# A change to a kernel

A Trainium2 kernel in raw Bass. Each change is traced through the code before it is run; then its result is given, and at the end why.

## The inputs

From the reference program:

~~~python
kernel_name = 'mk_prb_d1_jaxref_r8_e1c778'
~~~

The reference program's inputs, by name, type and shape:

~~~text
L0_attn_x: float32 [1, 1024, 256]
L0_attn_Wq: float32 [256, 256]
L0_attn_Wk: float32 [256, 256]
L0_attn_Wv: float32 [256, 256]
L0_attn_Wg: float32 [256, 16]
L0_attn_bg: float32 [16]
L0_attn_Wo: float32 [256, 256]
L0_attn_bo: float32 [256]
L0_ffn_W_q: float32 [256, 128]
L0_ffn_keys: float32 [2, 64, 64]
L0_ffn_down_embed: float32 [512, 256]
L0_ffn_up_embed: float32 [512, 256]
L0_ffn_gate_w: float32 [256, 1024]
L0_ffn_up_w: float32 [256, 1024]
L0_ffn_down_w: float32 [1024, 256]
~~~

## The kernel

This version passes the check below. Parts that the changes do not touch are left out, as marked.

~~~python
from contextlib import ExitStack
import concourse.bass as bass
from concourse import mybir
F32 = mybir.dt.float32
F32R = mybir.dt.float32r
BF16 = mybir.dt.bfloat16
U32 = mybir.dt.uint32
ALU = mybir.AluOpType
ACT = mybir.ActivationFunctionType
AX = mybir.AxisListType
P = 128
N_TOK = 1024
HID = 256
KC = HID // P
NT = N_TOK // P
NG = NT
HEADS = 16
D = HID // HEADS
E1 = D + 1
HG = 2
HPG = HEADS // HG
INTER = 1024
MC = INTER // P
NEXP = 512
EC = NEXP // P
NKEY = 64
TOPK = 8
NXI = NEXP // NKEY
EPS_DEN = 1e-6
EPS_LN = 1e-5
BETA_MIN, BETA_MAX = 0.8, 0.9995
MARK = -3.0e38
HALVES = 2
HT = N_TOK // HALVES
GPH = NG // HALVES
CPH = NT // HALVES
RANKED = 2
PIECES = 2 * MC + EC
HI, LO = 0, 1
PASSES = ((HI, HI), (HI, LO), (LO, HI))
CONST_PARTS = [("rankweight", TOPK), ("xno", NXI * TOPK), ("chunkcol", NT), ("ident", P), ("cos", NT * D), ("sin", NT * D),
               ("headrows", HG * P), ("causal", P), ("headblock", HPG * E1), ("keyno", NKEY * TOPK)]
def const_columns():
    at, out = 0, {}
    for name, n in CONST_PARTS:
        out[name] = (at, at + n)
        at += n
    return out, at
def build(nc, x, Wq, Wk, Wv, Wg, bg, Wo, bo, W_qr, keys, down_embed, up_embed, gate_w, up_w, down_w, consts, out):
# ... lines 50 to 53 left out
    def rows(w):
        return w.rearrange("(k p) n -> p k n", p=P)
    with ExitStack() as ctx:
        def sb(name, shape, dt=F32):
            return ctx.enter_context(nc.sbuf_tensor(name, shape, dt))
        def sem(name):
            return ctx.enter_context(nc.semaphore(name))
        bank = [ctx.enter_context(nc.psum_tensor(f"bank{i}", [P, 512], F32)) for i in range(8)]
# ... lines 62 to 70 left out
        early_p = act_p[:, :, :, :].rearrange("p s m n -> p s (m n)")
# ... lines 72 to 82 left out
        ROPES = 3
# ... lines 84 to 89 left out
        N_EARLY = KC * 2 * HID + KC * (HID + HEADS) + KC * P + 2 * 2 * NKEY
        early = sb("early", [P, N_EARLY])
        sc = early[:, 0:2048].rearrange("p (u s i n) -> p u s i n", u=2, s=2, i=4)
        WVG, WQR, KEYS, WQK = range(4)
        EARLY = ((KC, HID + HEADS), (KC, P), (2, 2 * NKEY), (KC, 2 * HID))
        def early_at(i):
            return sum(k * n for k, n in EARLY[:i])
        def early_w(i, part=None):
            k, n = EARLY[i]
            t = early if part is None else early_p[:, part]
            return t[:, early_at(i):early_at(i + 1)].rearrange("p (k n) -> p k n", k=k)
# ... lines 101 to 140 left out
        def con(name):
            a, b = cols[name]
            if b <= n_kept:
                return cst[:, a:b]
            if name == "ident":
                return yrank[:, 6:8, :].rearrange("p g n -> p (g n)")
            return recur[:, a - cols["cos"][0]:b - cols["cos"][0]] if b <= n_rope else brief[:, a - n_rope:b - n_rope]
        rdec = sb("rdec", [P, NT, HEADS])
        endcol = sb("endcol", [P, NT])
        enddec = sb("enddec", [P, HG, NT])
# ... lines 151 to 153 left out
        START = (4, 2)
        def steps(H, q):
            return [(H * CPH + cl, q - START[H] - 4 * cl) for cl in range(CPH)]
# ... lines 157 to 170 left out
        S = {n: sem(n) for n in names}
        block = ctx.enter_context(nc.Block())
        def group_cols(g, within=N_TOK):
            T, j = divmod(g % (2 * within // (2 * P)), 2)
            return slice(T * 2 * P + j, (T + 1) * 2 * P - 1 + j, 2)
        PLACES = PIECES + GPH
        def gate_place(u):
            return (u // MC) * PLACES + 2 * (u % MC)
        def h_place(v):
            return (v // EC) * PLACES + 2 * MC + v % EC
        def fin_place(g):
            return (g // GPH) * PLACES + PIECES + g % GPH
        def place_bank(n):
            return bank[3 + n] if n < 2 else bank[(n - 2) % 3]
        def wait_place_free(eng, n):
            if n < 5:
                return
            H, q = divmod(n - 3, PLACES)
            if q < 2 * MC and q % 2 == 0:
                eng.wait_ge(S["silu_ready"], H * MC + q // 2 + 1)
            elif q < 2 * MC:
                eng.wait_ge(S["mlp_ready"], H * MC + q // 2 + 1)
            elif q < PIECES:
                eng.wait_ge(S["h_ready"], H * EC + q - 2 * MC + 1)
            else:
                eng.wait_ge(S["fin_ready"], H * GPH + q - PIECES + 1)
        def stage_items():
            for w, dst in ((gate_w, gate_p), (up_w, up_p)):
                for k in range(KC):
                    yield w[k * P:(k + 1) * P, :], INTER, dst[:, :, k, :]
            for i in range(2):
                yield rows(down_w)[:, 4 * i:4 * i + 4, :], 1024, down_p[:, :, 4 * i:4 * i + 4, :].rearrange("p s m n -> p s (m n)")
            yield rows(up_embed), 1024, ue_p[:, :, :, :].rearrange("p s m n -> p s (m n)")
            yield rows(Wo), 512, wo_p[:, :, :, :].rearrange("p s m n -> p s (m n)")
        staged = list(stage_items())
        def wait_split(eng, w):
            eng.wait_ge(S[f"stage{w % 2}_lo"], w // 2 + 1)
        def split_weights(eng, ops, w):
            _src, n, dst = staged[w]
            eng.wait_ge(S["stage_hi"], w + 1)
            ops.tensor_tensor(dst[:, LO], stage[:, w % 2, 0:n], dst[:, HI].bitcast(F32), ALU.subtract).then_inc(S[f"stage{w % 2}_lo"], 1)
# ... lines 212 to 246 left out
        def tok_parts(c, unit, which):
            src = phi[:, c, which * HID + unit * P:which * HID + (unit + 1) * P].rearrange("p (h d) -> p h d", d=D)
            dst = qk_tok[:, which, unit * HPG:(unit + 1) * HPG, :, :]
            twice = src.unsqueeze(2).broadcast_to([P, HPG, 2, D])
            if which == 0:
                return twice, dst[:, :, 0:4:2, :], dst[:, :, 1:4:2, :]
            return twice, dst[:, :, 0:2, :], dst[:, :, 2:4, :]
        @block.gpsimd
        def _(pool):
# ... lines 256 to 262 left out
            def rotate(t):
                pool.wait_ge(S["ropeAB_ready"], 2 * t + 2)
                a, b = (z.rearrange("p (h s d) -> p h s d", s=2, d=D // 2) for z in (ropeA[:, t % ROPES], phi[:, t]))
                for s in range(2):
                    g.tensor_tensor(a[:, :, s, :], a[:, :, s, :], b[:, :, 1 - s, :], ALU.add).then_inc(S["rot_ready"], 1)
            def key_scale(t):
                pool.wait_ge(S["phi_ready"], t + 1)
                pool.wait_ge(S["rdec_ready"], 1)
                kk = phi[:, t, HID:2 * HID].rearrange("p (h d) -> p h d", d=D)
                g.tensor_tensor(kk, kk, rdec[:, t].unsqueeze(2).broadcast_to([P, HEADS, D]), ALU.mult).then_inc(S["kp_ready"], 1)
            def tok_lo(c, unit):
                pool.wait_ge(S["tok_hi"], 4 * c + 2 * unit + 2)
                for which in range(2):
                    twice, hi, lo = tok_parts(c, unit, which)
                    g.tensor_tensor(lo, twice, hi.bitcast(F32), ALU.subtract).then_inc(S["tok_lo"], 1)
            def act_lo(u):
                pool.wait_ge(S["act_hi"], u + 1)
                g.tensor_tensor(act_p[:, LO, u % MC, :], sil[:, u % 2], act_p[:, HI, u % MC, :].bitcast(F32), ALU.subtract).then_inc(S["act_lo"], 1)
            def pair_sums():
                for side in range(2):
                    pool.wait_ge(S["top_ready"], NG * side + NG)
                g.tensor_tensor(pair.rearrange("p g (a b) -> p g a b", b=TOPK),
                                top[:, 0].unsqueeze(3).broadcast_to([P, NG, TOPK, TOPK]),
                                top[:, 1].unsqueeze(2).broadcast_to([P, NG, TOPK, TOPK]), ALU.add).then_inc(S["pair_ready"], 1)
            def weight_exponents():
                pool.wait_ge(S["topi_ready"], 2 * NG)
                g.tensor_tensor(xw[:], route[:, 0, :, 0:NXI], top[:, 0, :, 0:1].broadcast_to([P, NG, NXI]), ALU.subtract).then_inc(S["wdif_ready"], 1)
                g.tensor_tensor(yw, yw, top[:, 1, :, 0:1].broadcast_to([P, NG, NKEY]), ALU.subtract).then_inc(S["wdif_ready"], 1)
            def pair_exponents():
                pool.wait_ge(S["marked_ready"], NG)
                g.tensor_tensor(pair, pair, pair8[:, :, 0:1].broadcast_to([P, NG, TOPK * TOPK]), ALU.subtract).then_inc(S["pdif_ready"], 1)
            def weigh_pairs():
                pool.wait_ge(S["chosen_ready"], 1)
                pool.wait_ge(S["pexp_ready"], 1)
                g.tensor_tensor(pair, pair, chosen, ALU.mult).then_inc(S["psel_ready"], 1)
                pool.wait_ge(S["xmatch_ready"], 1)
                pool.wait_ge(S["rowcount_ready"], 1)
                g.tensor_tensor(xmatch, xmatch, rowcount[:].unsqueeze(2).broadcast_to([P, NG, NXI, TOPK]), ALU.mult).then_inc(S["xmatchc_ready"], 1)
            def scale_xw():
                pool.wait_ge(S["xw_exp"], 1)
                pool.wait_ge(S["rtotal_ready"], 1)
                g.tensor_tensor(xw[:], xw[:], rtotal[:].unsqueeze(2).broadcast_to([P, NG, NXI]), ALU.mult).then_inc(S["xw_ready"], 1)
            def probabilities(q):
                b = q % GPH
                pool.wait_ge(S["prob0_ready"], q + 1)
                pool.wait_ge(S["yw_exp"], 1)
                g.tensor_tensor(prob[:, b], prob[:, b], yw[:, q].unsqueeze(1).broadcast_to([P, NXI, NKEY]), ALU.mult).then_inc(S["prob1_ready"], 1)
                pool.wait_ge(S["prob1_ready"], q + 1)
                pool.wait_ge(S["xw_ready"], 1)
                g.tensor_tensor(prob[:, b], prob[:, b], xw[:, q].unsqueeze(2).broadcast_to([P, NXI, NKEY]), ALU.mult).then_inc(S["prob_ready"], 1)
            pool.wait_ge(S["early_hi"], 1)
            at_v = slice(early_at(WVG), early_at(WVG + 1))
            g.tensor_tensor(early_p[:, LO, at_v], early[:, at_v], early_p[:, HI, at_v].bitcast(F32), ALU.subtract).then_inc(S["v_w_lo"], 1)
            split_weights(pool, g, 0)
            split_weights(pool, g, 2)
            pair_sums()
            weight_exponents()
            for t in range(NT):
                rotate(t)
                if t == 3:
                    pair_exponents()
                if t == 6:
                    key_scale(0)
            tok_lo(0, 0)
            tok_lo(0, 1)
            act_lo(0)
            key_scale(1)
            act_lo(1)
            for H in range(HALVES):
                for q in range(START[0] if H == 0 else 0, PIECES):
                    if q < 2 * MC and q % 2 == 1:
                        act_lo(H * MC + q // 2)
                    for c, step in steps(H, q):
                        if step == 0 and c + 2 < NT:
# ... lines 337 to 348 left out
                    if (H, q) in ((0, 15), (0, 19), (1, 1), (1, 3)):
                        T = 2 * H + (q % 15 >= 3)
                        pool.wait_ge(S[f"x_again{T}"], 16)
                        pool.wait_ge(S["bo_in"], 16)
                        g.tensor_tensor(fin[:, 2 * T:2 * T + 2], fin[:, 2 * T:2 * T + 2], bo_sb.unsqueeze(1).broadcast_to([P, 2, HID]), ALU.add).then_inc(S["xb_ready"], 1)
        @block.scalar
        def _(act):
            a = nc.scalar
            a.dma_start(con("ident"), consts[:, cols["ident"][0]:cols["ident"][1]]).then_inc(S["ident_in"], 16)
            def root(T):
                act.wait_ge(S["std_in"], T + 1)
                a.activation(std[:, 2 * T:2 * T + 2], std[:, 2 * T:2 * T + 2], ACT.Sqrt).then_inc(S["std_ready"], 1)
            root(0)
            act.wait_ge(S["ident_in"], 16)
            a.activation(identr[:], con("ident"), ACT.Copy).then_inc(S["identr_ready"], 1)
            root(1)
            root(2)
            def early_hi(i, j, when, count, event):
                act.wait_ge(S[when], count)
                at = slice(early_at(i), early_at(j))
                a.activation(early_p[:, HI, at], early[:, at], ACT.Copy).then_inc(S[event], 1)
            def xnT_hi(g):
                act.wait_ge(S["xnT_done"], g + 1)
                a.activation(xnT[:, HI, :, group_cols(g)], bank[g % 3][:, 0:2 * P].rearrange("p (k n) -> p k n", k=KC), ACT.Copy).then_inc(S["xnT_hi"], 1)
            def qrT_hi(half):
                act.wait_ge(S["qr_done"], half + 1)
                a.activation(qrT[:, HI, half * 512:half * 512 + 512], bank[3 + half][:], ACT.Copy).then_inc(S["qrT_hi"], 1)
            def copy_route(half):
                act.wait_ge(S["route_done"], half + 1)
                a.activation(route[:, half].rearrange("p g n -> p (g n)"), bank[(5, 3)[half]][:], ACT.Copy).then_inc(S["route_ready"], 1)
            def copy_v(t):
                act.wait_ge(S["v_done"], t + 1)
                b = bank[6 + t % 2]
                a.activation(v1[:, t, :, 0:D], b[:, 0:HID].rearrange("p (h d) -> p h d", d=D), ACT.Copy).then_inc(S["v_ready"], 1)
                a.activation(beta[:, t * HEADS:(t + 1) * HEADS], b[:, HID:HID + HEADS], ACT.Copy).then_inc(S["z_ready"], 1)
            def weights_hi(w):
                _src, n, dst = staged[w]
                act.wait_ge(S[f"stage{w % 2}_in"], 16 * (w // 2 + 1))
                a.activation(dst[:, HI], stage[:, w % 2, 0:n], ACT.Copy).then_inc(S["stage_hi"], 1)
            def tok_hi(c, unit):
                act.wait_ge(S["kp_ready"], c + 1)
                if c >= 1:
                    act.wait_ge(S["t_done"], 4 * (c - 1) + 2 * unit + 2)
                for which in range(2):
                    twice, hi, _lo = tok_parts(c, unit, which)
                    a.activation(hi, twice, ACT.Copy).then_inc(S["tok_hi"], 1)
            def silu(u):
                act.wait_ge(S["gate_done"], u + 1)
                if u >= 2:
                    act.wait_ge(S["act_lo"], u - 1)
                a.activation(sil[:, u % 2], place_bank(gate_place(u))[:], ACT.Silu).then_inc(S["silu_ready"], 1)
            def act_hi(u):
                act.wait_ge(S["mlp_ready"], u + 1)
                a.activation(act_p[:, HI, u % MC, :], sil[:, u % 2], ACT.Copy).then_inc(S["act_hi"], 1)
            xnT_hi(0)
            xnT_hi(1)
# ... lines 405 to 417 left out
            weights_hi(1)
            act.wait_ge(S["v1_ones"], 1)
            copy_v(0)
            copy_v(1)
# ... lines 422 to 430 left out
            for k in range(KC):
                act.wait_ge(S["deT_done"], k + 1)
                a.activation(deT[:, HI, k], bank[(4, 5)[k]][:], ACT.Copy).then_inc(S["deT_hi"], 1)
            act.wait_ge(S["zb_ready"], 1)
            a.activation(beta, beta, ACT.Exp, scale=-1.0).then_inc(S["zexp_ready"], 1)
            weights_hi(3)
            for t in range(NT):
                act.wait_ge(S["rot_ready"], 2 * t + 2)
                a.activation(phi[:, t], ropeA[:, t % ROPES], ACT.Relu).then_inc(S["feat_in"], 1)
                a.activation(ropeA[:, t % ROPES], ropeA[:, t % ROPES], ACT.Exp).then_inc(S["feat_in"], 1)
                if t == 2:
                    act.wait_ge(S["wdif_ready"], 2)
                    a.activation(xw[:], xw[:], ACT.Exp).then_inc(S["xw_exp"], 1)
                    a.activation(yw, yw, ACT.Exp).then_inc(S["yw_exp"], 1)
                if t == 5:
                    act.wait_ge(S["pdif_ready"], 1)
                    a.activation(pair, pair, ACT.Exp).then_inc(S["pexp_ready"], 1)
            tok_hi(0, 0)
            tok_hi(0, 1)
            silu(0)
            silu(1)
            act_hi(0)
            act_hi(1)
            def copy_round(c, r):
                act.wait_ge(S["t_done"], 4 * c + r + 1)
                if c >= 1:
                    act.wait_ge(S["s_done"], 4 * (c - 1) + 2 * (r // 2) + 2)
                if c == CPH and r == 0:
                    act.wait_ge(S["fin_done"], GPH)
                a.activation(qk4[:, r], bank[5][:].rearrange("p (w i n) -> p w i n", w=2, i=2), ACT.Copy).then_inc(S["t_ready_act"], 1)
            def copy_qT(c):
                act.wait_ge(S["qT_done"], c)
                a.activation(qT, bank[7][:, 0:HID].rearrange("p (k n) -> p k n", k=HG), ACT.Copy).then_inc(S["qT_ready"], 1)
            def yT_hi(c):
                act.wait_ge(S["yT_done"], c + 1)
                at = (c % CPH) * P
                a.activation(yT[:, HI, :, at:at + P], bank[7][:, 0:HID].rearrange("p (k n) -> p k n", k=HG), ACT.Copy).then_inc(S["yT_hi"], 1)
            def coef_hi(g):
                act.wait_ge(S["coefprod_ready"], g + 1)
                if g % GPH >= 2:
                    act.wait_ge(S["fin_done"], g - 1)
                a.activation(coef[:, g % 2, HI], hT[:, :, group_cols(g, HT)], ACT.Copy).then_inc(S["coef_hi"], 1)
            def attention(H, q):
                for c, step in steps(H, q):
                    if step == 0:
                        copy_round(c, 0)
                    if step == 2:
                        copy_round(c, 2)
                    if step == 4 and c >= 1:
                        copy_qT(c)
                    if step == 6:
                        yT_hi(c)
                for c, step in steps(H, q):
                    if step in (1, 3) and c + 1 < NT:
                        tok_hi(c + 1, step // 2)
            for H in range(HALVES):
                for q in range(START[0] if H == 0 else 0, PIECES):
                    if q < 2 * MC and q % 2 == 0:
                        silu(H * MC + q // 2)
                    elif q >= 2 * MC:
                        v = H * EC + q - 2 * MC
                        act.wait_ge(S["h_done"], v + 1)
                        if v == 0:
                            act.wait_ge(S["yrank_steps"], 4 * (NG // RANKED))
                        a.activation(hT[:, v % EC, :], place_bank(h_place(v))[:], ACT.Silu).then_inc(S["h_ready"], 1)
                    attention(H, q)
                    if q < 2 * MC and q % 2 == 1:
                        act_hi(H * MC + q // 2)
                    if H == 0 and q in (4, 6, 8, 10):
                        weights_hi(2 + q // 2)
                attention(H, PIECES)
                for i in range(GPH):
                    coef_hi(H * GPH + i)
                    attention(H, PIECES + i + 1)
        @block.tensor
        def _(pe):
            t_ = nc.tensor
            def product(out_, pairs_):
                n = len(pairs_) * len(PASSES)
                i = 0
                for lhs, rhs in pairs_:
                    for a, b in PASSES:
                        mm = t_.matmul(out_, lhs(a), rhs(b), start=i == 0, stop=i == n - 1)
                        i += 1
                return mm
            def gate_or_up(u, w_p, n, event):
                m, half = u % MC, u // MC
                if u == 0:
                    pe.wait_ge(S["xnT_lo"], NG)
                    for w in ((0, 1) if w_p is gate_p else (2, 3)):
                        wait_split(pe, w)
                wait_place_free(pe, n)
                product(place_bank(n)[:], [(lambda s, k=k: w_p[:, s, k, m * P:(m + 1) * P], lambda s, k=k: xnT[:, s, k, half * HT:(half + 1) * HT])
                                           for k in range(KC)]).then_inc(S[event], 1)
            PRELUDE = {t: (u, w_p, gate_place(u) + i, ("gate_done", "up_done")[i])
                       for t, (u, i, w_p) in zip((3, 4, 5, 6), ((0, 0, gate_p), (0, 1, up_p), (1, 0, gate_p), (1, 1, up_p)))}
            pe.wait_ge(S["identr_ready"], 1)
            def transpose_xn(g):
                pe.wait_ge(S["xn_ready"], g + 1)
                if g >= 3:
                    pe.wait_ge(S["xnT_lo"], g - 2)
                for k in range(KC):
                    mm = t_.transpose(bank[g % 3][:, k * P:(k + 1) * P], xn[:, g % 2, k * P:(k + 1) * P], ident)
                mm.then_inc(S["xnT_done"], 1)
            def queries(half):
                pe.wait_ge(S["route_w_lo"], 1)
                pe.wait_ge(S["xnT_lo"], 4 * half + 4)
                product(bank[3 + half][:], [(lambda s, k=k: early_w(WQR, s)[:, k, :], lambda s, k=k: xnT[:, s, k, half * 512:half * 512 + 512])
                                            for k in range(KC)]).then_inc(S["qr_done"], 1)
            def routing(half):
                pe.wait_ge(S["qrT_lo"], half + 1)
                for i in range(4):
                    c = (4 * half + i) * P
                    mm = product(bank[(5, 3)[half]][:, i * P:(i + 1) * P], [(lambda s: qrT[:, s, c:c + P], lambda s: early_w(KEYS, s)[:, half, :])])
                mm.then_inc(S["route_done"], 1)
            def v_and_z(t):
                if t == 0:
                    pe.wait_ge(S["v_w_lo"], 1)
                if t % 2 == 0:
                    pe.wait_ge(S["xnT_lo"], t + 2)
                if t >= 2:
                    pe.wait_ge(S["z_ready"], t - 1)
                product(bank[6 + t % 2][:, 0:HID + HEADS], [(lambda s, k=k: xnT[:, s, k, t * P:(t + 1) * P], lambda s, k=k: early_w(WVG, s)[:, k, :])
                                                            for k in range(KC)]).then_inc(S["v_done"], 1)
# ... lines 555 to 576 left out
            for t in range(NT):
                if t >= 2:
                    pe.wait_ge(S["ropeAB_ready"], 2 * (t - 1))
                product(bank[6 + t % 2][:], [(lambda s, k=k: xnT[:, s, k, t * P:(t + 1) * P], lambda s, k=k: early_w(WQK, s)[:, k, :])
                                             for k in range(KC)]).then_inc(S["qk_done"], 1)
                if t == 1:
                    pe.wait_ge(S["beta_ready"], 1)
                    pe.wait_ge(S["deT_lo"], KC)
                    t_.transpose(bank[5][:, 0:P], beta, ident).then_inc(S["betaT_done"], 1)
                if t in PRELUDE:
                    gate_or_up(*PRELUDE[t])
                if t == 4:
                    pe.wait_ge(S["rdecT_ready"], 1)
                    t_.transpose(bank[5][:, 0:P], decT, ident).then_inc(S["rdec_done"], 1)
                    pe.wait_ge(S["consts_in"], 48)
                    for hg in range(HG):
                        mm = t_.matmul(bank[5][:, P + hg * NT:P + (hg + 1) * NT], con("headrows")[:, hg * P:(hg + 1) * P], endcol[:], start=True, stop=True)
                    mm.then_inc(S["enddec_done"], 1)
            def down_embed_products(v):
                e, half = v % EC, v // EC
                n = h_place(v)
                wait_place_free(pe, n)
                if v == 0:
                    pe.wait_ge(S["deT_lo"], KC)
                product(place_bank(n)[:], [(lambda s, k=k: deT[:, s, k, e * P:(e + 1) * P], lambda s, k=k: xnT[:, s, k, half * HT:(half + 1) * HT])
                                           for k in range(KC)]).then_inc(S["h_done"], 1)
            def transpose_round(c, r):
                pe.wait_ge(S["tok_lo"], 4 * c + 2 * (r // 2) + 2)
                if c == 0 and r == 0:
                    pe.wait_ge(S["rdec_ready"], 1)
                    pe.wait_ge(S["enddec_ready"], 1)
                if r % 2 == 1:
                    pe.wait_ge(S["t_ready_act"], 2 * c + r // 2 + 1)
# ... lines 610 to 633 left out
            def chunk_update(c):
                if c == 0:
                    pe.wait_ge(S["ropeAB_ready"], 2 * NT)
                else:
                    pe.wait_ge(S["y_ready"], c)
                for hg in range(HG):
                    mm = t_.matmul(bank[6][:, hg * HPG * E1:(hg + 1) * HPG * E1], phi[:, c, HID + hg * P:HID + (hg + 1) * P],
                                   v1[:, c, hg * HPG:(hg + 1) * HPG, :].rearrange("p h e -> p (h e)"), start=True, stop=True)
                mm.then_inc(S["u_done"], 1)
            def q_transposes(c):
                pe.wait_ge(S["yT_lo"], c)
                if c >= 2:
                    pe.wait_ge(S["y_done"], c)
                for k in range(HG):
                    mm = t_.transpose(bank[7][:, k * P:(k + 1) * P], phi[:, c, k * P:(k + 1) * P], ident)
                mm.then_inc(S["qT_done"], 1)
            def y_transposes(c):
                pe.wait_ge(S["y_ready"], c + 1)
                if c >= 1:
                    pe.wait_ge(S["qT_ready"], c)
                for k in range(HG):
                    mm = t_.transpose(bank[7][:, k * P:(k + 1) * P], y[:, k * HPG:(k + 1) * HPG, :].rearrange("p h d -> p (h d)"), ident)
                mm.then_inc(S["yT_done"], 1)
# ... lines 657 to 674 left out
            def prob_transposes(g):
                pe.wait_ge(S["prob_ready"], g + 1)
                pe.wait_ge(S["beyond2_ready"], g // GPH + 1)
                if g % GPH >= 2:
                    pe.wait_ge(S["coefprod_ready"], g - 1)
                elif g % GPH == 0:
                    pe.wait_ge(S["sc_ready"], 4 * CPH * (g // GPH + 1))
                for e in range(EC):
                    mm = t_.transpose(bank[3 + g % 2][:, e * P:(e + 1) * P], prob[:, g % GPH, 2 * e:2 * e + 2, :].rearrange("p i j -> p (i j)"), ident)
                mm.then_inc(S["pT_done"], 1)
            def attention(H, q):
                for c, step in steps(H, q):
                    if step == 4:
                        scores(c, 1)
                        if c >= 1:
                            q_transposes(c)
                    if step == 5:
                        outputs(c)
                    if step == 6:
                        y_transposes(c)
                for c, step in steps(H, q):
                    if step in (0, 1, 3):
                        transpose_round(c, step)
                    if step == 2:
                        scores(c, 0)
                        transpose_round(c, 2)
                        if c < NT - 1:
                            chunk_update(c)
# ... lines 703 to 741 left out
        def _(dve):
            v = nc.vector
            def statistics(T):
                dve.wait_ge(S[f"x{T}_in"], 16)
                for g in (2 * T, 2 * T + 1):
                    v.bn_stats(stats[:, g, :], x_sb[:, g, :]).then_inc(S["stat_ready"], 1)
                for g in (2 * T, 2 * T + 1):
                    dve.wait_ge(S["stat_ready"], g + 1)
                    v.bn_aggr(mv[:, g, :], stats[:, g, :]).then_inc(S["aggr_ready"], 1)
                dve.wait_ge(S["aggr_ready"], 2 * T + 2)
                v.tensor_scalar(std[:, 2 * T:2 * T + 2], mv[:, 2 * T:2 * T + 2, 1], EPS_LN, None, ALU.add).then_inc(S["std_in"], 1)
            def xnT_lo(g):
                dve.wait_ge(S["xnT_hi"], g + 1)
                gc = group_cols(g)
                v.tensor_tensor(xnT[:, LO, :, gc], bank[g % 3][:, 0:2 * P].rearrange("p (k n) -> p k n", k=KC), xnT[:, HI, :, gc].bitcast(F32),
                                ALU.subtract).then_inc(S["xnT_lo"], 1)
            def qrT_lo(half):
                dve.wait_ge(S["qrT_hi"], half + 1)
                v.tensor_tensor(qrT[:, LO, half * 512:half * 512 + 512], bank[3 + half][:], qrT[:, HI, half * 512:half * 512 + 512].bitcast(F32),
                                ALU.subtract).then_inc(S["qrT_lo"], 1)
            statistics(0)
            statistics(1)
            for T in range(NG // 2):
# ... lines 765 to 767 left out
                for g in (2 * T, 2 * T + 1):
                    if g >= 2:
                        dve.wait_ge(S["xnT_done"], g - 1)
                    v.tensor_scalar(xn[:, g % 2, :], x_sb[:, g, :], mv[:, g, 0:1], rstd[:, g:g + 1], ALU.subtract, ALU.mult).then_inc(S["xn_ready"], 1)
                    if g >= 2:
                        xnT_lo(g - 2)
                if T + 2 < NG // 2:
                    statistics(T + 2)
            xnT_lo(NG - 2)
            xnT_lo(NG - 1)
            dve.wait_ge(S["route_w_hi"], 1)
            at = slice(early_at(WQR), early_at(WQK))
            v.tensor_tensor(early_p[:, LO, at], early[:, at], early_p[:, HI, at].bitcast(F32), ALU.subtract).then_inc(S["route_w_lo"], 1)
            dve.wait_ge(S["early_hi"], 2)
            at = slice(early_at(WQK), N_EARLY)
            v.tensor_tensor(early_p[:, LO, at], early[:, at], early_p[:, HI, at].bitcast(F32), ALU.subtract).then_inc(S["qk_w_lo"], 1)
            qrT_lo(0)
            qrT_lo(1)
            dve.wait_ge(S["consts_in"], 48)
            for dst, src in ((keyno[:].rearrange("p j b -> p (j b)"), "keyno"), (rankweight[:], "rankweight"), (causal[:], "causal"), (headblock[:], "headblock")):
                v.tensor_copy(dst, con(src)).then_inc(S["bf_consts"], 1)
            split_weights(dve, v, 1)
# ... lines 790 to 800 left out
            for k in range(KC):
                dve.wait_ge(S["deT_hi"], k + 1)
                v.tensor_tensor(deT[:, LO, k], bank[(4, 5)[k]][:], deT[:, HI, k].bitcast(F32), ALU.subtract).then_inc(S["deT_lo"], 1)
            def rope(t):
                dve.wait_ge(S["qk_done"], t + 1)
                if t >= ROPES:
                    dve.wait_ge(S["phi_ready"], t - ROPES + 1)
                if t == NT - 3:
                    dve.wait_ge(S["enddec_done"], 1)
                b = bank[6 + t % 2][:].rearrange("p (h d) -> p h d", d=D)
                for z, w in ((ropeA[:, t % ROPES], "cos"), (phi[:, t], "sin")):
                    v.tensor_tensor(z.rearrange("p (h d) -> p h d", d=D), b,
                                    con(w)[:, t * D:(t + 1) * D].unsqueeze(1).broadcast_to([P, 2 * HEADS, D]), ALU.mult).then_inc(S["ropeAB_ready"], 1)
            def feature(t):
                dve.wait_ge(S["feat_in"], 2 * t + 2)
                v.scalar_tensor_tensor(phi[:, t, :], ropeA[:, t % ROPES], 1.0, phi[:, t], ALU.min, ALU.add).then_inc(S["phi_ready"], 1)
            def mlp(u):
                dve.wait_ge(S["silu_ready"], u + 1)
                dve.wait_ge(S["up_done"], u + 1)
                v.tensor_tensor(sil[:, u % 2], sil[:, u % 2], place_bank(gate_place(u) + 1)[:], ALU.mult).then_inc(S["mlp_ready"], 1)
            def choose_pairs():
                dve.wait_ge(S["pair_ready"], 1)
                for g in range(NG):
                    v.max(pair8[:, g, :], pair[:, g, :]).then_inc(S["pair8_ready"], 1)
                for g in range(NG):
                    dve.wait_ge(S["pair8_ready"], g + 1)
                    v.match_replace(chosen[:, g, :], pair8[:, g, :], pair[:, g, :], MARK).then_inc(S["marked_ready"], 1)
                dve.wait_ge(S["topi_ready"], 2 * NG)
                v.tensor_copy(xi[:], topi[:, 0]).then_inc(S["xi_ready"], 1)
                v.tensor_copy(yi[:], topi[:, 1]).then_inc(S["xi_ready"], 1)
            def count_pairs():
                dve.wait_ge(S["marked_ready"], NG)
                v.tensor_scalar(chosen, chosen, MARK, None, ALU.is_equal).then_inc(S["chosen_ready"], 1)
                dve.wait_ge(S["chosen_ready"], 1)
                v.tensor_reduce(rowcount[:], chosen.rearrange("p g (a b) -> p g a b", b=TOPK), AX.X, ALU.add).then_inc(S["rowcount_ready"], 1)
            def match_x():
                dve.wait_ge(S["xi_ready"], 1)
                dve.wait_ge(S["phi_ready"], NT)
                v.tensor_tensor(xmatch, xi[:].unsqueeze(2).broadcast_to([P, NG, NXI, TOPK]),
                                con("xno").rearrange("p (i a) -> p i a", a=TOPK).unsqueeze(1).broadcast_to([P, NG, NXI, TOPK]), ALU.is_equal).then_inc(S["xmatch_ready"], 1)
            for t in range(NT):
                rope(t)
                if t == 0:
                    dve.wait_ge(S["zexp_ready"], 1)
                    v.tensor_scalar(beta, beta, 1.0, None, ALU.add).then_inc(S["zden_ready"], 1)
                    dve.wait_ge(S["zden_ready"], 1)
                    v.reciprocal(beta, beta).then_inc(S["zrec_ready"], 1)
                    dve.wait_ge(S["zrec_ready"], 1)
                    v.tensor_scalar(beta, beta, BETA_MIN, BETA_MAX, ALU.max, ALU.min).then_inc(S["beta_ready"], 1)
                if t == 2:
                    dve.wait_ge(S["betaT_done"], 1)
                    v.tensor_copy(betaT, bank[5][:, 0:P]).then_inc(S["betaT_ready"], 1)
                    dve.wait_ge(S["betaT_ready"], 1)
                    v.tensor_tensor_scan(decT, betaT, betaT, 1.0, ALU.mult, ALU.min).then_inc(S["decT_ready"], 1)
                    dve.wait_ge(S["decT_ready"], 1)
                    v.tensor_scalar(endcol[:], con("chunkcol"), decT[:, P - 1:P], None, ALU.mult).then_inc(S["endcol_ready"], 1)
                    dve.wait_ge(S["endcol_ready"], 1)
                    v.reciprocal(decT, decT).then_inc(S["rdecT_ready"], 1)
                if t == 5:
                    dve.wait_ge(S["rdec_done"], 1)
                    v.tensor_copy(rdec[:].rearrange("p t h -> p (t h)"), bank[5][:, 0:P]).then_inc(S["rdec_ready"], 1)
                    dve.wait_ge(S["enddec_done"], 1)
                    v.tensor_copy(enddec[:].rearrange("p k t -> p (k t)"), bank[5][:, P:P + HG * NT]).then_inc(S["enddec_ready"], 1)
                if t == 1:
                    split_weights(dve, v, 3)
                if t >= 2:
                    feature(t - 2)
                if t == 3:
                    choose_pairs()
                if t == 6:
                    count_pairs()
            feature(NT - 2)
            feature(NT - 1)
            mlp(0)
            mlp(1)
            def rank_y(n):
                gs = slice(n * RANKED, (n + 1) * RANKED)
                if n == 0:
                    dve.wait_ge(S["bf_consts"], 4)
                    dve.wait_ge(S["xi_ready"], 2)
                else:
                    dve.wait_ge(S["yrank_steps"], 4 * n)
                v.tensor_tensor(ymatch, yi[:, gs, :].unsqueeze(2).broadcast_to([P, RANKED, NKEY, TOPK]),
                                keyno[:].unsqueeze(1).broadcast_to([P, RANKED, NKEY, TOPK]), ALU.is_equal).then_inc(S["ymatch_ready"], 1)
                dve.wait_ge(S["ymatch_ready"], n + 1)
                ym = ymatch.rearrange("p g j b -> p (g j) b")
                v.tensor_tensor(ym, ym, rankweight[:].unsqueeze(1).broadcast_to([P, RANKED * NKEY, TOPK]), ALU.mult).then_inc(S["yrank_steps"], 1)
                dve.wait_ge(S["yrank_steps"], 4 * n + 1)
                y4 = yt4.rearrange("p g j b -> p (g j) b")
                v.tensor_tensor(y4, ym[:, :, 0:4], ym[:, :, 4:8], ALU.add).then_inc(S["yrank_steps"], 1)
                dve.wait_ge(S["yrank_steps"], 4 * n + 2)
                v.tensor_tensor(ym[:, :, 0:2], y4[:, :, 0:2], y4[:, :, 2:4], ALU.add).then_inc(S["yrank_steps"], 1)
                dve.wait_ge(S["yrank_steps"], 4 * n + 3)
                v.tensor_tensor(yrank[:, gs, :].rearrange("p g j -> p (g j)"), ym[:, :, 0], ym[:, :, 1], ALU.add).then_inc(S["yrank_steps"], 1)
            def sums():
                dve.wait_ge(S["psel_ready"], 1)
                v.tensor_reduce(rowsum[:], pair.rearrange("p g (a b) -> p g a b", b=TOPK), AX.X, ALU.add).then_inc(S["rowsum_ready"], 1)
                dve.wait_ge(S["rowsum_ready"], 1)
                v.tensor_reduce(total[:], rowsum[:], AX.X, ALU.add).then_inc(S["total_ready"], 1)
                dve.wait_ge(S["total_ready"], 1)
                v.scalar_tensor_tensor(beyond[:], xi[:], float(NXI), rowsum[:], ALU.is_ge, ALU.mult).then_inc(S["beyond_ready"], 1)
                v.reciprocal(rtotal[:], total[:]).then_inc(S["rtotal_ready"], 1)
                dve.wait_ge(S["beyond_ready"], 1)
                v.tensor_reduce(beyond1[:], beyond[:], AX.X, ALU.add).then_inc(S["beyond1_ready"], 1)
                dve.wait_ge(S["xmatchc_ready"], 1)
                v.tensor_reduce(xcount[:], xmatch, AX.X, ALU.add).then_inc(S["xcount_ready"], 1)
                dve.wait_ge(S["xcount_ready"], 1)
                v.tensor_scalar(xcount[:], xcount[:], -1.0, float(TOPK), ALU.mult, ALU.add).then_inc(S["xlimit_ready"], 1)
                dve.wait_ge(S["rtotal_ready"], 1)
                dve.wait_ge(S["beyond1_ready"], 1)
                v.tensor_tensor(beyond1[:], beyond1[:], rtotal[:], ALU.mult).then_inc(S["beyond1_ready"], 1)
            def prob_mask(g):
                dve.wait_ge(S["xlimit_ready"], 1)
                dve.wait_ge(S["yrank_steps"], 4 * (g // RANKED + 1))
                if g < GPH:
                    for w in (-2, -1):
                        wait_split(dve, len(staged) + w)
                else:
                    dve.wait_ge(S["pT_done"], g - GPH + 1)
                v.tensor_tensor(prob[:, g % GPH], yrank[:, g].unsqueeze(1).broadcast_to([P, NXI, NKEY]),
                                xcount[:, g].unsqueeze(2).broadcast_to([P, NXI, NKEY]), ALU.is_gt).then_inc(S["prob0_ready"], 1)
            def copy_round(c, r):
                dve.wait_ge(S["t_done"], 4 * c + r + 1)
                if c >= 1:
                    dve.wait_ge(S["s_done"], 4 * (c - 1) + 2 * (r // 2) + 2)
                v.tensor_copy(qk4[:, r], bank[5][:].rearrange("p (w i n) -> p w i n", w=2, i=2)).then_inc(S["t_ready_dve"], 1)
            def mask(c, unit):
                if unit == 0 and c >= 1:
                    dve.wait_ge(S["y_done"], c)
                for odd in range(2):
                    dve.wait_ge(S["s_done"], 4 * c + 2 * unit + odd + 1)
                    v.tensor_tensor(sc[:, unit, odd], bank[3 + odd][:].rearrange("p (i n) -> p i n", n=P),
                                    causal[:].unsqueeze(1).broadcast_to([P, 4, P]), ALU.mult).then_inc(S["sc_ready"], 1)
            def chunk_sum(c):
                dve.wait_ge(S["u_done"], c + 1)
                dve.wait_ge(S["enddec_ready"], 1)
                if c >= 1:
                    dve.wait_ge(S["state_ready"], 2 * c)
                for hg in range(HG):
                    v.scalar_tensor_tensor(upd[:, hg], bank[6][:, hg * HPG * E1:(hg + 1) * HPG * E1], enddec[:, hg, c:c + 1],
                                           headblock[:], ALU.mult, ALU.mult).then_inc(S["upd_ready"], 1)
            def advance_state(c):
                for hg in range(HG):
                    dve.wait_ge(S["upd_ready"], 2 * c + hg + 1)
                    if c == 0:
                        v.tensor_copy(state[:, hg], upd[:, hg]).then_inc(S["state_ready"], 1)
                    else:
                        v.scalar_tensor_tensor(state[:, hg], state[:, hg], enddec[:, hg, c:c + 1], upd[:, hg], ALU.mult, ALU.add).then_inc(S["state_ready"], 1)
            def normalise(c):
                yb = bank[6][:, 0:HEADS * E1].rearrange("p (h e) -> p h e", e=E1)
                dve.wait_ge(S["y_done"], c + 1)
                v.scalar_tensor_tensor(den[:], rdec[:, c, :], EPS_DEN, yb[:, :, D], ALU.mult, ALU.add).then_inc(S["den_ready"], 1)
                dve.wait_ge(S["den_ready"], c + 1)
                v.reciprocal(rden[:], den[:]).then_inc(S["rden_ready"], 1)
                dve.wait_ge(S["rden_ready"], c + 1)
                if c == 0:
                    dve.wait_ge(S["psel_ready"], 1)
                if c >= 1:
                    dve.wait_ge(S["yT_done"], c)
                v.tensor_tensor(y, yb[:, :, 0:D], rden[:].unsqueeze(2).broadcast_to([P, HEADS, D]), ALU.mult).then_inc(S["y_ready"], 1)
            def yT_lo(c):
                dve.wait_ge(S["yT_hi"], c + 1)
                at = (c % CPH) * P
                v.tensor_tensor(yT[:, LO, :, at:at + P], bank[7][:, 0:HID].rearrange("p (k n) -> p k n", k=HG), yT[:, HI, :, at:at + P].bitcast(F32),
                                ALU.subtract).then_inc(S["yT_lo"], 1)
            def finish(g):
                dve.wait_ge(S["fin_done"], g + 1)
                dve.wait_ge(S["xb_ready"], g // 2 + 1)
                v.tensor_tensor(fin[:, g], place_bank(fin_place(g))[:, 0:HID], fin[:, g], ALU.add).then_inc(S["fin_ready"], 1)
            def coef_product(g):
                dve.wait_ge(S["pT_done"], g + 1)
                dve.wait_ge(S["h_ready"], (g // GPH + 1) * EC)
                hg_ = hT[:, :, group_cols(g, HT)]
                v.tensor_tensor(hg_, bank[3 + g % 2][:].rearrange("p (e n) -> p e n", n=P), hg_, ALU.mult).then_inc(S["coefprod_ready"], 1)
            def coef_lo(g):
                dve.wait_ge(S["coef_hi"], g + 1)
                if g % GPH >= 2:
                    dve.wait_ge(S["fin_done"], g - 1)
                v.tensor_tensor(coef[:, g % 2, LO], hT[:, :, group_cols(g, HT)], coef[:, g % 2, HI].bitcast(F32), ALU.subtract).then_inc(S["coef_lo"], 1)
            def attention(H, q):
                for c, step in steps(H, q):
                    if step == 4:
                        mask(c, 1)
                    if step == 5:
                        normalise(c)
                        if c < NT - 1:
                            advance_state(c)
                    if step == 6:
                        yT_lo(c)
                for c, step in steps(H, q):
                    if step == 1:
                        copy_round(c, 1)
                    if step == 3:
                        copy_round(c, 3)
                    if step == 2:
                        mask(c, 0)
                        if c < NT - 1:
                            chunk_sum(c)
            match_x()
            for H in range(HALVES):
                for q in range(START[0] if H == 0 else 0, PIECES):
                    if q < 2 * MC and q % 2 == 1:
                        mlp(H * MC + q // 2)
                    attention(H, q)
                    if H == 0:
                        if q in (4, 6, 8, 10):
                            split_weights(dve, v, 2 + q // 2)
                        if q in (6, 7, 15, 16):
                            rank_y((6, 7, 15, 16).index(q))
                        if q == 9:
                            sums()
                        if q in (12, 13, 16, 17):
                            prob_mask((12, 13, 16, 17).index(q))
                    elif q in (2, 4, 6, 8):
                        prob_mask(GPH + q // 2 - 1)
                attention(H, PIECES)
                dve.wait_ge(S["prob_ready"], (H + 1) * GPH)
                dve.wait_ge(S["beyond1_ready"], 2)
                v.tensor_tensor(prob[:, :, NXI - 1, NKEY - 1], prob[:, :, NXI - 1, NKEY - 1], beyond1[:, H * GPH:(H + 1) * GPH], ALU.add).then_inc(S["beyond2_ready"], 1)
                coef_product(H * GPH)
                for g in range(H * GPH, (H + 1) * GPH):
                    coef_lo(g)
# ... lines 1023 to 1030 left out
    def put(name, a):
        lo, hi = cols[name]
        c[:, lo:hi] = np.broadcast_to(np.asarray(a, np.float32).reshape(-1 if np.ndim(a) == 1 else P, *([] if np.ndim(a) == 1 else [-1])), (P, hi - lo))
# ... lines 1034 to 1049 left out
_INS = ["L0_attn_x", "L0_attn_Wq", "L0_attn_Wk", "L0_attn_Wv", "L0_attn_Wg", "L0_attn_bg", "L0_attn_Wo", "L0_attn_bo",
        "L0_ffn_W_q", "L0_ffn_keys", "L0_ffn_down_embed", "L0_ffn_up_embed", "L0_ffn_gate_w", "L0_ffn_up_w", "L0_ffn_down_w"]
def kernel(**inputs):
# ... lines 1053 to 1057 left out
    for name in _INS:
        a = np.ascontiguousarray(inputs[name])
        arrays[name] = a
        args.append(nc.dram_tensor(name, a.shape, mybir.dt.from_np(a.dtype), kind="ExternalInput").ap())
    arrays["constants"] = constants()
    args.append(nc.dram_tensor("constants", arrays["constants"].shape, F32, kind="ExternalInput").ap())
    out = nc.dram_tensor("out", (1, N_TOK, HID), F32, kind="ExternalOutput").ap()
# ... lines 1065 to 1068 left out
~~~

## The check

Each version is built for the chip and then run in the instruction-level simulator with its race detector on. The run must end, and the outputs must be finite and agree with the reference within bounds. A version can fail by a data race, a semaphore race, a deadlock, NaN or inf, wrong values, a read of memory that it has not written, or a refusal by the build. The simulator fills memory that was never written with NaN and refuses most reads of bytes that still belong to an earlier tile. The race detector takes semaphore waits and drains, with what follows from them, as order. Queue order serves between TensorE's matmuls and transposes, except in the row-tile case below; on another engine it does not order a compute instruction's write after an earlier compute instruction's read, whatever the distance. It also counts as data races, when nothing orders them, two engines on one PSUM bank and 32-partition quadrant, reads included; two matmuls from different row tiles of one tiling mode into one bank and quadrant; and two Pool instructions in which different Q7 cores both read or both write the same 16 partitions, the cores being counted from each operand's start partition. A wait on an engine's compute instruction covers its earlier compute instructions. Most reads of SBUF or PSUM bytes last written under another tensor's name are refused, padding included.

## Change 1, to the kernel above

~~~diff
--- before.py
+++ after.py
@@ -310,6 +310,9 @@
                 pool.wait_ge(S["prob1_ready"], q + 1)
                 pool.wait_ge(S["xw_ready"], 1)
                 g.tensor_tensor(prob[:, b], prob[:, b], xw[:, q].unsqueeze(2).broadcast_to([P, NXI, NKEY]), ALU.mult).then_inc(S["prob_ready"], 1)
+            pool.wait_ge(S["route_w_hi"], 1)
+            at = slice(early_at(WQR), early_at(WQK))
+            g.tensor_tensor(early_p[:, LO, at], early[:, at], early_p[:, HI, at].bitcast(F32), ALU.subtract).then_inc(S["route_w_lo"], 1)
             pool.wait_ge(S["early_hi"], 1)
             at_v = slice(early_at(WVG), early_at(WVG + 1))
             g.tensor_tensor(early_p[:, LO, at_v], early[:, at_v], early_p[:, HI, at_v].bitcast(F32), ALU.subtract).then_inc(S["v_w_lo"], 1)
@@ -321,10 +324,12 @@
                 rotate(t)
                 if t == 3:
                     pair_exponents()
+                if t == 4:
+                    key_scale(0)
+                if t == 5:
+                    tok_lo(0, 0)
                 if t == 6:
-                    key_scale(0)
-            tok_lo(0, 0)
-            tok_lo(0, 1)
+                    tok_lo(0, 1)
             act_lo(0)
             key_scale(1)
             act_lo(1)
@@ -442,11 +447,12 @@
                     act.wait_ge(S["wdif_ready"], 2)
                     a.activation(xw[:], xw[:], ACT.Exp).then_inc(S["xw_exp"], 1)
                     a.activation(yw, yw, ACT.Exp).then_inc(S["yw_exp"], 1)
+                if t == 4:
+                    tok_hi(0, 0)
+                    tok_hi(0, 1)
                 if t == 5:
                     act.wait_ge(S["pdif_ready"], 1)
                     a.activation(pair, pair, ACT.Exp).then_inc(S["pexp_ready"], 1)
-            tok_hi(0, 0)
-            tok_hi(0, 1)
             silu(0)
             silu(1)
             act_hi(0)
@@ -485,15 +491,22 @@
                         tok_hi(c + 1, step // 2)
             for H in range(HALVES):
                 for q in range(START[0] if H == 0 else 0, PIECES):
+                    first = (H, q) == (0, START[0])
+                    if first:
+                        attention(H, q)
                     if q < 2 * MC and q % 2 == 0:
                         silu(H * MC + q // 2)
                     elif q >= 2 * MC:
                         v = H * EC + q - 2 * MC
                         act.wait_ge(S["h_done"], v + 1)
                         if v == 0:
+                            act.wait_ge(S["psel_ready"], 1)
+                            act.wait_ge(S["rowsum_ready"], 1)
+                        if v == 2:
                             act.wait_ge(S["yrank_steps"], 4 * (NG // RANKED))
                         a.activation(hT[:, v % EC, :], place_bank(h_place(v))[:], ACT.Silu).then_inc(S["h_ready"], 1)
-                    attention(H, q)
+                    if not first:
+                        attention(H, q)
                     if q < 2 * MC and q % 2 == 1:
                         act_hi(H * MC + q // 2)
                     if H == 0 and q in (4, 6, 8, 10):
@@ -585,7 +598,7 @@
                     t_.transpose(bank[5][:, 0:P], beta, ident).then_inc(S["betaT_done"], 1)
                 if t in PRELUDE:
                     gate_or_up(*PRELUDE[t])
-                if t == 4:
+                if t == 3:
                     pe.wait_ge(S["rdecT_ready"], 1)
                     t_.transpose(bank[5][:, 0:P], decT, ident).then_inc(S["rdec_done"], 1)
                     pe.wait_ge(S["consts_in"], 48)
@@ -775,9 +788,6 @@
                     statistics(T + 2)
             xnT_lo(NG - 2)
             xnT_lo(NG - 1)
-            dve.wait_ge(S["route_w_hi"], 1)
-            at = slice(early_at(WQR), early_at(WQK))
-            v.tensor_tensor(early_p[:, LO, at], early[:, at], early_p[:, HI, at].bitcast(F32), ALU.subtract).then_inc(S["route_w_lo"], 1)
             dve.wait_ge(S["early_hi"], 2)
             at = slice(early_at(WQK), N_EARLY)
             v.tensor_tensor(early_p[:, LO, at], early[:, at], early_p[:, HI, at].bitcast(F32), ALU.subtract).then_inc(S["qk_w_lo"], 1)
@@ -839,6 +849,11 @@
                 v.tensor_tensor(xmatch, xi[:].unsqueeze(2).broadcast_to([P, NG, NXI, TOPK]),
                                 con("xno").rearrange("p (i a) -> p i a", a=TOPK).unsqueeze(1).broadcast_to([P, NG, NXI, TOPK]), ALU.is_equal).then_inc(S["xmatch_ready"], 1)
             for t in range(NT):
+                if t == 4:
+                    dve.wait_ge(S["rdec_done"], 1)
+                    v.tensor_copy(rdec[:].rearrange("p t h -> p (t h)"), bank[5][:, 0:P]).then_inc(S["rdec_ready"], 1)
+                    dve.wait_ge(S["enddec_done"], 1)
+                    v.tensor_copy(enddec[:].rearrange("p k t -> p (k t)"), bank[5][:, P:P + HG * NT]).then_inc(S["enddec_ready"], 1)
                 rope(t)
                 if t == 0:
                     dve.wait_ge(S["zexp_ready"], 1)
@@ -856,23 +871,17 @@
                     v.tensor_scalar(endcol[:], con("chunkcol"), decT[:, P - 1:P], None, ALU.mult).then_inc(S["endcol_ready"], 1)
                     dve.wait_ge(S["endcol_ready"], 1)
                     v.reciprocal(decT, decT).then_inc(S["rdecT_ready"], 1)
-                if t == 5:
-                    dve.wait_ge(S["rdec_done"], 1)
-                    v.tensor_copy(rdec[:].rearrange("p t h -> p (t h)"), bank[5][:, 0:P]).then_inc(S["rdec_ready"], 1)
-                    dve.wait_ge(S["enddec_done"], 1)
-                    v.tensor_copy(enddec[:].rearrange("p k t -> p (k t)"), bank[5][:, P:P + HG * NT]).then_inc(S["enddec_ready"], 1)
                 if t == 1:
                     split_weights(dve, v, 3)
                 if t >= 2:
                     feature(t - 2)
                 if t == 3:
                     choose_pairs()
-                if t == 6:
-                    count_pairs()
             feature(NT - 2)
             feature(NT - 1)
             mlp(0)
             mlp(1)
+            count_pairs()
             def rank_y(n):
                 gs = slice(n * RANKED, (n + 1) * RANKED)
                 if n == 0:
@@ -1001,16 +1010,17 @@
                 for q in range(START[0] if H == 0 else 0, PIECES):
                     if q < 2 * MC and q % 2 == 1:
                         mlp(H * MC + q // 2)
+                    if H == 0:
+                        if q in (9, 12, 14, 17):
+                            rank_y((9, 12, 14, 17).index(q))
+                        if q == 13:
+                            sums()
                     attention(H, q)
                     if H == 0:
-                        if q in (4, 6, 8, 10):
-                            split_weights(dve, v, 2 + q // 2)
-                        if q in (6, 7, 15, 16):
-                            rank_y((6, 7, 15, 16).index(q))
-                        if q == 9:
-                            sums()
-                        if q in (12, 13, 16, 17):
-                            prob_mask((12, 13, 16, 17).index(q))
+                        if q in (5, 7, 8, 11):
+                            split_weights(dve, v, 4 + (5, 7, 8, 11).index(q))
+                        if q in (15, 16, 18, 19):
+                            prob_mask((15, 16, 18, 19).index(q))
                     elif q in (2, 4, 6, 8):
                         prob_mask(GPH + q // 2 - 1)
                 attention(H, PIECES)
~~~

### Trace

1. The hunks, in order.
 - Pool gains the `route_w_lo` subtract (`early`, `early_p[LO]`, waits `route_w_hi`) in front of `v_w_lo`.
 - Pool moves `key_scale(0)` to t=4, `tok_lo(0,0)` to t=5 and `tok_lo(0,1)` to t=6.
 - ACT moves `tok_hi(0,*)` to t=4.
 - ACT runs `attention` before `silu(2)` at (0,4). At v=0 it waits `psel_ready` and `rowsum_ready`; the `yrank_steps` wait moves to v=2.
 - PE moves the bank 5 transpose of `rdec_done` and the bank 5 matmuls of `enddec_done` from t=4 to t=3.
 - DVE drops the route subtract, copies bank 5 before `rope(4)`, and runs `count_pairs` after `mlp(1)`.
 - DVE places `rank_y` at 9,12,14,17 and `sums` at 13 (before attention), splits at 5,7,8,11, and `prob_mask` at 15,16,18,19.

2. Route subtract on Pool. Operands are SBUF only, which is legal: the Trainium skill (GPSIMD Engine Reference) bars only PSUM there. Is there a cycle? The new wait needs ACT's `route_w_hi`, whose line is left out. It must precede `qrT_hi`, because `qrT_hi` needs `queries`, which waits `route_w_lo`. ACT waits for Pool's `v_w_lo` only later: `copy_v` needs `v_done`, hence `v_w_lo`. `early_hi` is also an ACT event, so no cycle shows in the printed lines.

3. Who overwrites these bytes later? `sc` is `early[:, 0:2048]` and DVE writes it in `mask` after `s_done`. PE issued `scores` after `queries`, which waited `route_w_lo`, so the Pool read is covered. `act_p` is overwritten after `mlp_ready`, through `up_done` on PE, likewise behind `queries`. Both are ordered.

4. Bank 5 on PE at t=3. `rdecT_ready` comes from DVE at t=2 after `betaT` was copied out of bank 5, so the new transpose follows that read. `endcol_ready` precedes the reciprocal, so `endcol` is covered too. PE gets to t=3 with `ropeAB_ready` >= 4 (rope 0 and 1). `gate_or_up` u=0 needs splits 0 (Pool) and 1 (DVE), both in front of the loops.
 DVE at t=4 waits `rdec_done` before `rope(4)`; PE at t=3 needs nothing from `rope(4)`. The next bank 5 write is `transpose_round(0,0)`, which waits `rdec_ready` and `enddec_ready`. `rope(5)` still waits `enddec_done`, now met earlier.

5. Loops of Pool and ACT. Pool t=4: `rotate(4)` needs `ropeAB_ready` 10. `rope(4)` needs `phi_ready` 2, from `feature(1)` at t=3. Then `key_scale(0)` needs `phi_ready` 1 and `rdec_ready` 1, both present.
 ACT t=4 needs `rot_ready` 10, then `kp_ready` 1. Pool t=5: `rotate(5)` needs `ropeAB_ready` 12; `rope(5)` needs `phi_ready` 3 (`feature(2)`, t=4), which needs `feat_in` 6. Then `tok_lo(0,0)` needs `tok_hi` 2, and t=6 needs 4. ACT t=5 needs `pdif_ready`, given at Pool t=3. t=7 adds nothing. The chain advances.

6. Does the earlier `tok_lo` weaken an order used elsewhere? PE's `transpose_round(0,0)` no longer implies Pool's rotations 6 and 7. DVE writes `xmatch` only after `phi_ready` 8, through `feat_in` 16 and `rot_ready` 16, so those rotations are covered. PE's bank 6 write waits `ropeAB_ready` 16. The placement of `qk_tok` is left out; an overlap with a buffer live at t=4 to 7 cannot be seen.

7. ACT at (0,4). `copy_round(0,0)` waits `t_done` 1. Could PE need `silu(2)` first? Place 4 is under 5 and has no wait; place 5 needs `silu_ready` 2, already given before the loop. So PE reaches the transpose and no cycle forms. The wait `act_lo` >= 1 no longer precedes the `qk4` write; only hidden aliasing could care.

8. Splits. ACT gives `stage_hi` 5,6,7,8 at ends of q=4,6,8,10. DVE consumes at 5,7,8,11: each count is available. Slot reuse: w=6 reloads after w=4 is split at q=5, before ACT q=8; w=7 after q=7, before ACT q=10. `prob_mask(0)` at q=15 asks 4 on both semaphores, given at 8 and 11.

9. `count_pairs` later. It needs `marked_ready` 8 from t=3. Pool's `weigh_pairs` waits `chosen_ready` and `xmatch_ready`; `match_x` already ran after the features. `normalise(0)` at q=9 waits `psel_ready`. DVE supplies everything before q=4, so Pool can proceed. `chosen` is untouched by the features and `mlp` as printed.

10. `sums` at 13. Does a Pool wait on `rtotal_ready` close a circle? The call of `scale_xw` is left out. Before `sums`, DVE runs `mlp(6)`: `silu(6)` needs `act_lo` 5, that is `act_lo(4)` at Pool q=9. PE at q=12 transposes (2,0) and needs `tok_lo` 10; by the +1 pattern of `tok_hi`, that is also about Pool q=9. A call from the end of q=9 on is therefore safe. With the former `sums` at q=9, a call much earlier would only have stalled the schedule, so it is the less likely placing.
 `prob_mask(0)` at 15 needs Pool up to about q=11 (`act_lo(5)`), and `prob_mask(3)` at 19 about Pool q=15. The old masks at 12 and 17 make Pool calls earlier than that unlikely.

11. `hT`. At v=0 (q=16) ACT has passed `yT_hi(1)` at q=14, which needs `yT_done` 2, hence `y_ready` 2 from `normalise(1)` at DVE q=13. That instruction stands after all of `sums`, so every read there (`pair`, `xmatch`, `rowsum`) is covered. `rank_y(2)` and `rank_y(3)` at 14 and 17 are fenced only at v=2, so slots 0 and 1 must not hold `ymatch` or `yt4`; that layout is left out. The wait at q=18 needs DVE q=17, whose `rank_y` precedes its attention: no cycle.

12. `qT`, a view, is written by ACT at q=12 behind `qT_done` 1, `yT_lo` 1 (DVE q=10). The old `sums` lay before that; the new one lies after. Would `qT` hit a buffer that `sums` reads? `y` waits `psel_ready` and was written before the old `sums` read `pair`, so `y` lies off `pair`, plausibly on `chosen`, whose 512 columns hold both 256-column views. `chosen` is not read by `sums`. This fits but is not proved.

13. `rank_y` counts. n=0..3 in order, each after `yrank_steps` 4n. `prob_mask` g=0,1 need 4 (q=9), g=2,3 need 8 (q=12), and H=1 needs 12 and 16. Values are unchanged, as every moved operation has the same operands.

14. Weighing. No printed line yields a fault. The riskiest new access is ACT writing `hT` slots 0 and 1 before `rank_y(3)`, next to `qT` against the later `sums`. The first is closed for `sums` by `act.wait_ge(S["yT_done"], c + 1)` through `y_ready`, and for `rank_y` only by hidden layout. The forecast is a pass, with a data race from aliasing as the main alternative and a Pool deadlock behind it.

Verdict before the run: it passes the check (chance of passing: 66 in 100).

### Result

The version failed with a data race.

~~~text
PsumBankConflict: PSUM bank conflict (core 0): DVE READ(bank5) and the earlier PE WRITE(bank5) both use PSUM bank 5, partitions 0-31, and nothing orders them: the earlier instruction is PE instruction #142 and engine DVE is only synchronized with PE instructions through #140.
Prior Instruction I-891 :  PE Matmult out=[dt.float32@bank5_set+136:[[512, 128], [1, 8]]] in=[dt.float32@endcol_set:[[8, 128], [1, 8]], dt.float32@phi_set+2688:[[4096, 128], [1, 128]]] start_tensor_calc=True stop_tensor_calc=True tile_size=(128, 128) tile_position=(0, 0)  update:S[enddec_done]++1
Current Instruction I-2463 : DVE TensorCopy wait:S[rdec_done]>=1 out=[dt.float32@rdec_set:[[128, 128], [1, 128]]] in=[dt.float32@bank5_set:[[512, 128], [1, 128]]]  update:S[rdec_ready]++1
~~~

## Trying a fix

The message has DVE reading bank 5 for `rdec` while PE instruction #142, the second `headrows` matmul at column 136 (P + NT), writes the same bank. DVE is synchronized through #140, the transpose that gives `rdec_done`; the two matmuls follow it, and only the last gives `enddec_done`. Disjoint columns do not separate bank accesses. In the kernel before the change, `rope(5)` waited `enddec_done` before the copy at t=5, so the first copy was covered although its own wait names `rdec_done` alone. Change 1 moves the copies in front of `rope(4)` and loses that cover. A repair must put a wait for `enddec_done` before the first copy. Moving the existing wait up does that and keeps the early copies. No other printed place has this slip.

~~~diff
--- before.py
+++ after.py
@@ -852,6 +852,6 @@
                 if t == 4:
                     dve.wait_ge(S["rdec_done"], 1)
+                    dve.wait_ge(S["enddec_done"], 1)
                     v.tensor_copy(rdec[:].rearrange("p t h -> p (t h)"), bank[5][:, 0:P]).then_inc(S["rdec_ready"], 1)
-                    dve.wait_ge(S["enddec_done"], 1)
                     v.tensor_copy(enddec[:].rearrange("p k t -> p (k t)"), bank[5][:, P:P + HG * NT]).then_inc(S["enddec_ready"], 1)
                 rope(t)
~~~

Both copies now start after the last PE write to bank 5, and the next write, in `transpose_round(0, 0)`, still waits for both copies. PE needs only `rdecT_ready`, `endcol` and `consts_in` for its matmuls, all independent of `rope(4)`, so no cycle forms. The remaining risk is a second fault: hidden aliasing of `qk_tok`, `qT` or the `hT` slots, or the unseen place of `scale_xw` against the later `sums`. A pass is more likely than not. Chance of passing: 71 in 100.

The patched version passed the check.

The pass confirms that the missing wait was the fault; the patched version was not run on a chip. The patch cures it: both copies stay before `rope(4)`, and only the first copy's overlap with the `headrows` matmuls goes. The forecast's list names what the matmuls themselves need; to reach them at t=3 PE also waits `ropeAB_ready` 4 and, inside `gate_or_up`, `xnT_lo` and the splits, and none of these needs `rope(4)`. The sentence "A repair must put a wait for `enddec_done` before the first copy" is too strict: PE could instead issue the transpose after the two matmuls, so that `rdec_done` covers them.

## Why change 1 failed

The rule comes from the check: two engines on one PSUM bank and 32-partition quadrant are a race unless ordered, reads included, whatever the columns. A wait on an engine's compute instruction covers its earlier compute instructions, not the later ones. Before the change, `if t == NT - 3:` in `rope` supplied the order for these lines.

A chip can be harmed. The Trainium skill (PSUM) says that a TensorE write and a VectorE read on one bank and quadrant at once raise `PSUM_COLLISION`, disjoint columns included, and that colliding reads mostly return wrong data. The matmuls follow the transpose that releases DVE, and in the failing version nothing keeps the copy from running beside them, so an overlap is possible; no chip run shows it.

The trace in hindsight. Step 4 went wrong. It set down "DVE at t=4 waits `rdec_done` before `rope(4)`", then went on to the next bank 5 write and to "`rope(5)` still waits `enddec_done`, now met earlier". It never checked the first DVE copy against the two matmuls after the transpose, and went on as if `rdec_done` released the whole bank.

The line `if t == NT - 3:` in `rope` has a use of its own: the message has the matmul read `headrows` at `phi_set+2688`, which is inside `phi[:, 5]` (5 * 512 + 128), and `rope(5)` overwrites those bytes. That the same wait also ordered the old copy is easy to miss, because it stands in a helper and names neither `rdec` nor bank 5.

Step 14's "No printed line yields a fault" was therefore false. Its main alternative was a race from hidden aliasing, a different cause. Step 11 is false where it says that `rank_y(2)` is fenced only at v=2, and step 14 repeats it: ACT's `act_hi(7)` at q=15 waits `mlp_ready` 8, and DVE's `mlp(7)` stands after `rank_y(2)` at q=14, so only `rank_y(3)` is left to the hidden layout. The split counts of step 8 hold. The doubts of steps 6, 11 and 12 rest on hidden layout; the patched version keeps those placements and passed.

To carry over. When a PSUM read moves earlier, list every access another engine makes to that bank and quadrant around the awaited increment, whatever the columns, and check whether a wait inside a neighbouring helper, such as `rope` here, was what ordered the read before.
